# A change to a kernel

A Trainium2 kernel in raw Bass. Each change is traced through the code before it is run; then its result is given, and at the end why.

## The inputs

From the reference program:

~~~python
kernel_name = 'mk_seq_postln_d1_jaxref_r4_4725c7'
_drawn_inputs = setup_inputs
def setup_inputs(seed: int=0):
    np.random.seed(seed)
    _w = jnp.asarray
    def _L0_attn_setup():
        import jax, jax.numpy as jnp
        import numpy as np
        B, S, D, H = (4, 512, 256, 16)
        DH = D // H
        EPS = 1e-06
        def _phi(t):
            return jax.nn.elu(t) + 1.0
        key = jax.random.key(seed)
        ks = jax.random.split(key, 5)
        scale = 1.0 / np.sqrt(D)
        return {'x': jax.random.normal(ks[0], (B, S, D), dtype=jnp.float32), 'Wq': jax.random.normal(ks[1], (D, D), dtype=jnp.float32) * scale, 'Wk': jax.random.normal(ks[2], (D, D), dtype=jnp.float32) * scale, 'Wv': jax.random.normal(ks[3], (D, D), dtype=jnp.float32) * scale, 'Wo': jax.random.normal(ks[4], (D, D), dtype=jnp.float32) * scale}
    _L0_attn_in = _L0_attn_setup()
    def _L0_ffn_setup():
        import jax, jax.numpy as jnp
        import numpy as np
        EPS = 1e-05
        key = jax.random.key(seed)
        kx, kw, kb = jax.random.split(key, 3)
        B, S, K, N = (8, 2048, 256, 256)
        x = jax.random.normal(kx, (B, S, K), dtype=jnp.float32)
        W = jax.random.normal(kw, (N, K), dtype=jnp.float32) * 0.02
        weight_scale = jnp.maximum(jnp.max(jnp.abs(W), axis=1, keepdims=True) / 127.0, EPS)
        weight_int8 = jnp.clip(jnp.round(W / weight_scale), -128, 127).astype(jnp.int8)
        bias = jax.random.normal(kb, (N,), dtype=jnp.float32) * 0.01
        return {'x': x, 'weight_int8': weight_int8, 'weight_scale': weight_scale, 'bias': bias}
    _L0_ffn_in = _L0_ffn_setup()
    _d = {'L0_attn_x': _L0_attn_in['x'], 'L0_attn_Wq': _L0_attn_in['Wq'], 'L0_attn_Wk': _L0_attn_in['Wk'], 'L0_attn_Wv': _L0_attn_in['Wv'], 'L0_attn_Wo': _L0_attn_in['Wo'], 'L0_ffn_weight_int8': _L0_ffn_in['weight_int8'], 'L0_ffn_weight_scale': _L0_ffn_in['weight_scale'], 'L0_ffn_bias': _L0_ffn_in['bias']}
    _x0 = _d['L0_attn_x']
    _d['L0_attn_x'] = jax.random.normal(jax.random.fold_in(jax.random.key(seed), 1), (1, 4096, 256), dtype=_x0.dtype)
    del _x0
    return _d
def setup_inputs(seed=0):
    import zlib
    import numpy as np
    out = dict(_drawn_inputs(seed))
    spreads = {}
    factors = {'L0_attn_Wq': 6.543, 'L0_attn_Wk': 3.508, 'L0_ffn_bias': 5.853}
    for name, (base, spread) in spreads.items():
        noise = np.random.default_rng([zlib.crc32(name.encode()), seed]).standard_normal(out[name].shape)
        drawn = base * np.exp(spread * noise) if base else spread * noise
        out[name] = jnp.asarray(drawn.astype(out[name].dtype))
    for name, factor in factors.items():
        out[name] = (out[name] * factor).astype(out[name].dtype)
    return out
~~~

## The kernel

This version passes the check below. Parts that the changes do not touch are left out, as marked.

~~~python
import concourse.bass as bass
from concourse import mybir
from contextlib import ExitStack
def linear_attention_int8_ffn_kernel(nc, x, xT, wq, wk, wv, wo, w8T, w_scale, bias, out):
    fp32, fp32r, bf16, int8 = (mybir.dt.float32, mybir.dt.float32r, mybir.dt.bfloat16, mybir.dt.int8)
    ALU = mybir.AluOpType
    ACT = mybir.ActivationFunctionType
    AX = mybir.AxisListType
    P = 128
    S, D = x.shape
    T = S // P
    DK = D // P
    DH = 16
    H = D // DH
    PAIRS = H // 2
    PR = 2 * DH
    PAD = 3 * DH
    RING = 4
    BANKS = 4
    LN_EPS, DEN_EPS, SCALE_FLOOR = 1e-5, 1e-6, 1e-5
    MAGIC = 1.5 * 2.0 ** 23
    G = T // 2
    with ExitStack() as ctx:
        def sb(name, shape, dt=fp32):
            return ctx.enter_context(nc.sbuf_tensor(name, shape, dt))
        def pb(name):
            return ctx.enter_context(nc.psum_tensor(name, [P, 512], fp32))
        def sem(name):
            return ctx.enter_context(nc.semaphore(name))
        X = sb("X", [P, T * D])
        xt = [sb(f"xt{i}", [P, DK, P]) for i in range(2)]
        W = sb("W", [P, DK, 4 * D])
# ... lines 33 to 37 left out
        biasr = sb("biasr", [P, D])
        tri = sb("tri", [P, P])
        anti = sb("anti", [P, P])
        ident = sb("ident", [P, P])
# ... lines 42 to 44 left out
        eps_col = sb("eps_col", [P, 1])
        magic_col = sb("magic_col", [P, 2])
# ... lines 47 to 64 left out
        A = [sb(f"A{i}", [P, BANKS, 4, P]) for i in range(2)]
        oThi = sb("oThi", [P, DK, P], fp32r)
        oTlo = sb("oTlo", [P, DK, P], fp32r)
        xa = [sb(f"xa{i}", [P, D]) for i in range(2)]
# ... lines 69 to 73 left out
        rstd1 = sb("rstd1", [P, T])
        rowmax = sb("rowmax", [P, T])
        gmax = sb("gmax", [P, 1])
        gmax_all = sb("gmax_all", [P, 1])
        xs = sb("xs", [P, 1])
        inv_xs = sb("inv_xs", [P, 1])
        wxs = sb("wxs", [P, D])
        x1 = [sb(f"x1{i}", [P, 2 * D]) for i in range(2)]
        xv = [sb(f"xv{i}", [P, 2 * D]) for i in range(2)]
        xm = [sb(f"xm{i}", [P, 2 * D]) for i in range(2)]
        xi = [sb(f"xi{i}", [P, 2 * DK, P], bf16) for i in range(2)]
        xb = [sb(f"xb{i}", [P, 2 * D]) for i in range(2)]
        r1 = [sb(f"r1{i}", [P, 2 * D]) for i in range(2)]
        r2 = [sb(f"r2{i}", [P, 2 * D]) for i in range(2)]
        stats2 = sb("stats2", [P, 2, 6])
        mv2 = [sb(f"mv2{i}", [P, 2, 2]) for i in range(2)]
        std2 = [sb(f"std2{i}", [P, 2]) for i in range(2)]
        rstd2 = [sb(f"rstd2{i}", [P, 2]) for i in range(2)]
        shift2 = [sb(f"shift2{i}", [P, 2]) for i in range(2)]
        res = [sb(f"res{i}", [P, 2 * D]) for i in range(2)]
        QK = pb("QK")
        VP = pb("VP")
        ZS = pb("ZS")
        TA = pb("TA")
        TB = pb("TB")
        SC = [pb("SC0"), pb("SC1")]
        OY = pb("OY")
        xt_in = [sem("xt_in0"), sem("xt_in1")]
        x_in = [sem("x_in0"), sem("x_in1")]
# ... lines 103 to 143 left out
        y_done = sem("y_done")
        xa_done = sem("xa_done")
# ... lines 146 to 152 left out
        rstd1_done = sem("rstd1_done")
        rowmax_done = sem("rowmax_done")
        gmax_done = sem("gmax_done")
        gall_done = sem("gall_done")
        xs_done = sem("xs_done")
        inv_done = sem("inv_done")
        wxs_done = sem("wxs_done")
        x1_done = sem("x1_done")
        x1_odd_done = sem("x1_odd_done")
        xv_done = sem("xv_done")
        shift2_done = sem("shift2_done")
        xm_done = sem("xm_done")
        xit_done = sem("xit_done")
        xi_ready = sem("xi_ready")
        ffn_done = sem("ffn_done")
        xb_done = sem("xb_done")
        r1_done = sem("r1_done")
        r2_done = sem("r2_done")
        stats2_done = sem("stats2_done")
        mv2_done = sem("mv2_done")
        std2_done = sem("std2_done")
        rstd2_done = sem("rstd2_done")
        res_done = sem("res_done")
        stored = [sem("stored0"), sem("stored1")]
        def wait(eng, s, v):
            if not isinstance(v, int) or v > 0:
                eng.wait_ge(s, v)
        def live(t, n=T):
            return not isinstance(t, int) or 0 <= t < n
        def walk(eng, step, first, last, total, unroll):
            for n in range(first):
                step(n, n % unroll)
            with eng.Fori(first, last - unroll + 1, unroll) as n:
                for r in range(unroll):
                    step(n + r, r)
            for n in range(last, total):
                step(n, n % unroll)
        ON_ACT = (1,)
        ON_DVE = tuple(j for j in range(BANKS) if j not in ON_ACT)
        def taken(t, j):
            on, s = (ON_ACT, copied_act) if j in ON_ACT else (ON_DVE, masked_dve)
            return s, len(on) * t + on.index(j) + 1
        STEPS1 = T + 4
        STEPS2 = G + 5
        def pass1(eng, step, last=T):
            walk(eng, step, RING, last, STEPS1, RING)
        def pass2(eng, step):
            walk(eng, step, 8, G, STEPS2, 2)
        def tile_of(buf, t, n=1):
            return buf[:, bass.ds(t * D, n * D)]
        def pairs16(buf, first, n):
            v = buf[:, first:first + n, :].rearrange("p a (c e) -> p a c e", e=DH)
            return v[:, :, 0:PAD // DH:2, :]
        block = ctx.enter_context(nc.Block())
        @block.sync
        def _(sp):
            def load(n, b):
                if live(n):
                    wait(sp, x_lo, n - 1)
                    sp.dma_start(xt[b][:, :, :], xT[:, bass.ds(n * P, P)].rearrange("(k p) s -> p k s", p=P)).then_inc(xt_in[b], 16)
                    wait(sp, x_in[b], (n - b) * 8)
                    sp.dma_start(tile_of(X, n), x[bass.ds(n * P, P), :]).then_inc(x_in[b], 16)
            for i, w in enumerate((wq, wk, wv, wo)):
                sp.dma_start(W[:, :, i * D:(i + 1) * D], w.rearrange("(k p) n -> p k n", p=P)).then_inc(w_in, 16)
            load(0, 0)
            load(1, 1)
            sp.dma_start(W8[:, :, :], w8T.rearrange("(k p) n -> p k n", p=P)).then_inc(ffn_in, 16)
            sp.dma_start(wscale[:, :], w_scale).then_inc(ffn_in, 16)
            sp.dma_start(biasr[:, :], bias).then_inc(ffn_in, 16)
            with sp.Fori(2, T - 1, 2) as n:
                for b in range(2):
                    load(n + b, b)
            def store(g, b):
                h = g - 5
                if live(h, G):
                    wait(sp, res_done, 2 * h + 2)
                    sp.dma_start(out[bass.ds(h * 2 * P, 2 * P), :].rearrange("(t p) d -> p t d", p=P),
                                 res[1 - b][:, :].rearrange("p (t d) -> p t d", d=D)).then_inc(stored[1 - b], 16)
            pass2(sp, store)
            for b in range(2):
                sp.wait_ge(stored[b], 16 * (G // 2))
        @block.gpsimd
        def _(pool):
            pool.wait_ge(ones_set, 4)
            pool.affine_select(out=tri[:, :], in_=tri[:, :], compare_op=ALU.is_ge, fill=0.0, base=0,
                               pattern=[[1, P]], channel_multiplier=-1).then_inc(consts, 1)
            pool.affine_select(out=anti[:, :], in_=anti[:, :], compare_op=ALU.is_gt, fill=0.0, base=0,
                               pattern=[[-1, P]], channel_multiplier=1).then_inc(consts, 1)
            pool.affine_select(out=ident[:, :], in_=ident[:, :], compare_op=ALU.is_equal, fill=0.0, base=0,
                               pattern=[[1, P]], channel_multiplier=-1).then_inc(consts, 1)
            bm = block_mask[:, :].rearrange("p (a e) -> p a e", e=DH)
            pool.affine_select(out=bm, in_=bm, compare_op=ALU.is_ge, fill=0.0, base=0,
                               pattern=[[-DH, P // DH], [0, DH]], channel_multiplier=1).then_inc(consts, 1)
            pool.wait_ge(consts, 4)
            pool.affine_select(out=bm, in_=bm, compare_op=ALU.is_ge, fill=0.0, base=DH - 1,
                               pattern=[[DH, P // DH], [0, DH]], channel_multiplier=-1).then_inc(consts, 1)
            def step(n, r):
                split_x(n + 1, (r + 1) % 2)
                b = r % 2
                t = n - 2
                if live(t):
                    for i, j in enumerate(ON_ACT):
                        wait(pool, copied_act, len(ON_ACT) * t + i + 1)
                        a = A[b][:, j, :, :]
                        pool.tensor_tensor(a, a, tri[:, :].unsqueeze(1).broadcast_to([P, 4, P]),
                                           ALU.mult).then_inc(masked_pool, 1)
            def split_x(n, b):
                if live(n):
                    wait(pool, x_hi, n + 1)
                    wait(pool, v_done, n - 1)
                    pool.tensor_tensor(xlo[b][:, :, :], xt[b][:, :, :], xhi[b][:, :, :].bitcast(fp32),
                                       ALU.subtract).then_inc(x_lo, 1)
            split_x(0, 0)
            pass1(pool, step, T - RING)
            pool.wait_ge(gmax_done, 1)
            pool.partition_all_reduce(gmax_all[:, :], gmax[:, :], P, bass.bass_isa.ReduceOp.max).then_inc(gall_done, 1)
            def group(g, b):
                h = g - 1
                if live(h, G):
                    wait(pool, x1_done, h + 1)
                    wait(pool, x1_odd_done, h + 1)
                    wait(pool, r2_done, h - 1)
                    for i in range(2):
                        pool.tensor_tensor(xb[1 - b][:, i * D:(i + 1) * D], x1[1 - b][:, i * D:(i + 1) * D], biasr[:, :],
                                           ALU.add).then_inc(xb_done, 1)
            pass2(pool, group)
        @block.scalar
        def _(act):
            def step(n, r):
                b = r % 2
                t = n - 3
                if live(t):
                    wait(act, av_done, t + 1)
                    wait(act, y_done, t)
                    act.activation(oThi[:, :, :].rearrange("p k t -> p (k t)"), OY[:, 0:D],
                                   ACT.Copy).then_inc(ot_hi, 1)
                t = n - 1
                if live(t):
                    wait(act, kt_done, t + 1)
                    wait(act, score_done, BANKS * (t - 1))
                    act.activation(kT[1 - b][:, 0, :, :].rearrange("p k s -> p (k s)"), TA[:, 0:D],
                                   ACT.Copy).then_inc(kt_hi, 1)
                split_x(n + 1, 1 - b)
                t = n - 2
                if live(t):
                    for j in ON_ACT:
                        wait(act, score_done, BANKS * t + j + 1)
                        wait(act, av_done, t - 1)
                        act.activation(A[b][:, j, :, :].rearrange("p h t -> p (h t)"), SC[j % 2][:, :],
                                       ACT.Copy).then_inc(copied_act, 1)
                if live(n):
                    wait(act, qk_done, n + 1)
                    act.activation(neg[b][:, :], QK[:, :], ACT.Relu, scale=-1.0).then_inc(neg_done, 1)
                    wait(act, neg_done, n + 1)
                    wait(act, phi_done, n - 1)
                    act.activation(ex[b][:, :], neg[b][:, :], ACT.Exp, scale=-1.0).then_inc(exp_done, 1)
                if live(n):
                    wait(act, phi_done, n + 1)
                    wait(act, z_done, 2 * (n - 1))
                    act.activation(khl[b][:, 0, :], phi[b][:, D:2 * D], ACT.Copy).then_inc(k_hi, 1)
                if live(n):
                    wait(act, v_done, n + 1)
                    wait(act, av_done, n - RING + 1)
                    act.activation(pairs16(vpad[r], 0, PAIRS),
                                   VP[:, 0:D].rearrange("p (a c e) -> p a c e", c=2, e=DH),
                                   ACT.Copy).then_inc(v_ready, 1)
                t = n - 1
                if live(t):
                    wait(act, qt_done, t + 1)
                    wait(act, qs_done, t - RING + 1)
                    wait(act, score_done, BANKS * (t - 1))
                    src = TB[:, 0:D].rearrange("p (k t) -> p k t", k=DK)
                    act.activation(qT[(r - 1) % RING][:, :, :], src, ACT.Copy).then_inc(qt_ready, 1)
                    for odd in range(2):
                        act.activation(qThi[1 - b][:, :, odd, :], src, ACT.Copy,
                                       scale=parity[:, odd:odd + 1]).then_inc(qt_hi, 1)
            def split_x(n, b):
                if live(n):
                    wait(act, xt_in[b], (n - b) * 8 + 16)
                    wait(act, v_done, n - 1)
                    act.activation(xhi[b][:, :, :], xt[b][:, :, :], ACT.Copy).then_inc(x_hi, 1)
            split_x(0, 0)
            act.wait_ge(pads_zero, RING + 1)
            act.wait_ge(tri_ready, 3)
            pass1(act, step, T - RING)
            act.wait_ge(var_kept, T)
            act.activation(std1[:, :], var1[:, :], ACT.Sqrt, bias=eps_col[:, 0:1]).then_inc(std1_done, 1)
            def group(g, b):
                h = g - 2
                if live(h, G):
                    wait(act, xit_done, h + 1)
                    wait(act, ffn_done, h - 1)
                    wait(act, xb_done, 2 * (h + 1))
                    act.activation(xi[b][:, :, :].rearrange("p k t -> p (k t)"), [TA, TB][b][:, :], ACT.Identity,
                                   bias=magic_col[:, 1:2]).then_inc(xi_ready, 1)
                if live(g, G):
                    t = 2 * g
                    act.activation(x1[b][:, 0:D], tile_of(X, t), ACT.Copy,
                                   scale=rstd1[:, bass.ds(t, 1)]).then_inc(x1_done, 1)
                h = g - 1
                if live(h, G):
                    wait(act, x1_done, h + 1)
                    wait(act, x1_odd_done, h + 1)
                    wait(act, xm_done, h - 1)
                    act.activation(xv[1 - b][:, :], x1[1 - b][:, :], ACT.Identity,
                                   bias=magic_col[:, 0:1], scale=inv_xs[:, 0:1]).then_inc(xv_done, 1)
                h = g - 4
                if live(h, G):
                    wait(act, mv2_done, 2 * h + 2)
                    act.activation(std2[b][:, :], mv2[b][:, :, 1], ACT.Sqrt, bias=eps_col[:, 0:1]).then_inc(std2_done, 1)
                h = g - 5
                if live(h, G):
                    c = 1 - b
                    wait(act, shift2_done, h + 1)
                    wait(act, stored[c], (h - c) * 8)
                    for i in range(2):
                        act.activation(res[c][:, i * D:(i + 1) * D], r2[c][:, i * D:(i + 1) * D], ACT.Identity,
                                       bias=shift2[c][:, i:i + 1], scale=rstd2[c][:, i:i + 1]).then_inc(res_done, 1)
            act.wait_ge(rstd1_done, 1)
            pass2(act, group)
        @block.vector
        def _(dve):
            for buf in (tri, anti, ident, block_mask):
                dve.memset(buf[:, :], 1.0).then_inc(ones_set, 1)
            for buf in vpad + [state[0]]:
                dve.memset(buf[:, :, :], 0.0).then_inc(pads_zero, 1)
            dve.memset(eps_col[:, :], LN_EPS).then_inc(ones_set, 1)
            for i, v in enumerate((MAGIC, -MAGIC)):
                dve.memset(magic_col[:, i:i + 1], v).then_inc(ones_set, 1)
            dve.wait_ge(w_in, 64)
            dve.tensor_copy(Whi[:, :, :], W[:, :, :]).then_inc(w_hi, 1)
            dve.wait_ge(w_hi, 1)
            dve.tensor_tensor(Wlo[:, :, :], W[:, :, :], Whi[:, :, :].bitcast(fp32), ALU.subtract).then_inc(w_lo, 1)
            dve.wait_ge(consts, 5)
            dve.tensor_copy(tri_r[:, :], tri[:, :]).then_inc(tri_ready, 1)
            dve.tensor_copy(anti_r[:, :], anti[:, :]).then_inc(tri_ready, 1)
            dve.tensor_reduce(parity[:, :], block_mask[:, :].rearrange("p (a c e) -> p c a e", c=2, e=DH)[:, :, :, 0],
                              AX.X, ALU.add).then_inc(tri_ready, 1)
            dve.wait_ge(ffn_in, 48)
            dve.tensor_copy(Wb[:, :, :], W8[:, :, :].bitcast(int8)).then_inc(wb_ready, 1)
            dve.wait_ge(pads_zero, RING + 1)
            dve.wait_ge(ones_set, 7)
            dve.wait_ge(tri_ready, 3)
            def mask(t, b, k):
                if k in ON_ACT:
                    return
                wait(dve, score_done, BANKS * t + k + 1)
                wait(dve, av_done, t - 1)
                dve.tensor_tensor(A[b][:, k, :, :], SC[k % 2][:, :].rearrange("p (h t) -> p h t", t=P),
                                  tri[:, :].unsqueeze(1).broadcast_to([P, 4, P]),
                                  ALU.mult).then_inc(masked_dve, 1)
            def step(n, r):
                b, c = r % 2, (r + 1) % 2
# ... lines 406 to 437 left out
                if live(n - 1):
                    wait(dve, kt_hi, n)
                    dve.tensor_tensor(kT[c][:, 1, :, :].rearrange("p k s -> p (k s)"), TA[:, 0:D],
                                      kT[c][:, 0, :, :].rearrange("p k s -> p (k s)").bitcast(fp32),
                                      ALU.subtract).then_inc(kt_lo, 1)
                if live(n - 1):
                    wait(dve, den_done, n)
                    dve.tensor_scalar(den_eps[:, :], den[:, :], DEN_EPS, None, ALU.add).then_inc(den_eps_done, 1)
                if live(n - 2):
                    mask(n - 2, b, 1)
                if live(n - 1):
                    wait(dve, den_eps_done, n)
                    dve.reciprocal(rden[:, :], den_eps[:, :]).then_inc(rden_done, 1)
                t = n - 4
                if live(t):
                    wait(dve, centred, t + 1)
                    dve.tensor_scalar(var1[:, bass.ds(t, 1)], mean_var[b][:, 1:2], 0.0, None,
                                      ALU.max).then_inc(var_kept, 1)
                    dve.tensor_reduce(absmax[:, bass.ds(t, 1)], tile_of(X, t), AX.X, ALU.max,
                                      apply_absolute_value=True).then_inc(absmax_done, 1)
                if live(n - 1):
                    wait(dve, rden_done, n)
                    wait(dve, qt_done, n - 2)
                    dve.tensor_tensor(qn[c][:, :].rearrange("p (h e) -> p h e", e=DH),
                                      phi[c][:, 0:D].rearrange("p (h e) -> p h e", e=DH),
                                      rden[:, :].unsqueeze(2).broadcast_to([P, H, DH]),
                                      ALU.mult).then_inc(qn_ready, 1)
                if live(n):
                    wait(dve, exp_done, n + 1)
                    wait(dve, kv_done, n - 1)
                    dve.scalar_tensor_tensor(out=phi[b][:, :], in0=QK[:, :], scalar=1.0, in1=ex[b][:, :],
                                             op0=ALU.add, op1=ALU.max).then_inc(phi_done, 1)
                if live(n - 2):
                    mask(n - 2, b, 2)
                if live(n):
                    wait(dve, k_hi, n + 1)
                    dve.tensor_tensor(khl[b][:, 1, :], phi[b][:, D:2 * D], khl[b][:, 0, :].bitcast(fp32),
                                      ALU.subtract).then_inc(k_lo, 1)
                t = n - 3
                if live(t):
                    wait(dve, y_done, t + 1)
                    wait(dve, x_in[c], (t - c) * 8 + 16)
                    dve.tensor_tensor(xa[c][:, :], OY[:, D:2 * D], tile_of(X, t), ALU.add).then_inc(xa_done, 1)
                if live(n - 2):
                    mask(n - 2, b, 3)
                if live(n - 1):
                    for odd in range(2):
                        wait(dve, qt_hi, 2 * (n - 1) + odd + 1)
                        dve.scalar_tensor_tensor(out=qTlo[c][:, :, odd, :], in0=qT[(r - 1) % RING][:, :, :],
                                                 scalar=parity[:, odd:odd + 1],
                                                 in1=qThi[c][:, :, odd, :].bitcast(fp32),
                                                 op0=ALU.mult, op1=ALU.subtract).then_inc(qt_lo, 1)
            pass1(dve, step)
            dve.wait_ge(std1_done, 1)
            dve.reciprocal(rstd1[:, :], std1[:, :]).then_inc(rstd1_done, 1)
            dve.wait_ge(rstd1_done, 1)
            dve.wait_ge(absmax_done, T)
            dve.tensor_tensor(rowmax[:, :], absmax[:, :], rstd1[:, :], ALU.mult).then_inc(rowmax_done, 1)
            dve.wait_ge(rowmax_done, 1)
            dve.tensor_reduce(gmax[:, :], rowmax[:, :], AX.X, ALU.max).then_inc(gmax_done, 1)
            dve.wait_ge(gall_done, 1)
            dve.tensor_scalar(xs[:, :], gmax_all[:, :], 1.0 / 127.0, SCALE_FLOOR, ALU.mult, ALU.max).then_inc(xs_done, 1)
            dve.wait_ge(xs_done, 1)
            dve.reciprocal(inv_xs[:, :], xs[:, :]).then_inc(inv_done, 1)
            dve.tensor_scalar(wxs[:, :], wscale[:, :], xs[:, 0:1], None, ALU.mult).then_inc(wxs_done, 1)
            dve.wait_ge(inv_done, 1)
            dve.wait_ge(wxs_done, 1)
            def group(g, b):
                if live(g, G):
                    t = 2 * g + 1
                    wait(dve, xb_done, 2 * (g - 1))
                    wait(dve, xv_done, g - 1)
                    dve.tensor_scalar(x1[b][:, D:2 * D], tile_of(X, t), rstd1[:, bass.ds(t, 1)], None,
                                      ALU.mult).then_inc(x1_odd_done, 1)
                h = g - 3
                c = 1 - b
                if live(h, G):
                    wait(dve, ffn_done, h + 1)
                    dve.tensor_tensor(r1[c][:, :].rearrange("p (t d) -> p t d", d=D),
                                      SC[c][:, :].rearrange("p (t d) -> p t d", d=D),
                                      wxs[:, :].unsqueeze(1).broadcast_to([P, 2, D]),
                                      ALU.mult).then_inc(r1_done, 1)
                h = g - 1
                if live(h, G):
                    wait(dve, xv_done, h + 1)
                    wait(dve, xit_done, h - 1)
                    dve.tensor_scalar(xm[c][:, :], xv[c][:, :], MAGIC + 127.0, MAGIC - 128.0,
                                      ALU.min, ALU.max).then_inc(xm_done, 1)
                h = g - 3
                if live(h, G):
                    wait(dve, r1_done, h + 1)
                    wait(dve, xb_done, 2 * h + 2)
                    wait(dve, res_done, 2 * (h - 1))
                    dve.tensor_tensor(r2[c][:, :], r1[c][:, :], xb[c][:, :], ALU.add).then_inc(r2_done, 1)
                h = g - 4
                if live(h, G):
                    wait(dve, std2_done, h + 1)
                    dve.reciprocal(rstd2[b][:, :], std2[b][:, :]).then_inc(rstd2_done, 1)
                h = g - 3
                if live(h, G):
                    wait(dve, r2_done, h + 1)
                    for i in range(2):
                        dve.bn_stats(stats2[:, i, :], r2[c][:, i * D:(i + 1) * D]).then_inc(stats2_done, 1)
                    wait(dve, stats2_done, 2 * h + 2)
                h = g - 4
                if live(h, G):
                    wait(dve, rstd2_done, h + 1)
                    dve.scalar_tensor_tensor(out=shift2[b][:, :], in0=mv2[b][:, :, 0], scalar=-1.0, in1=rstd2[b][:, :],
                                             op0=ALU.mult, op1=ALU.mult).then_inc(shift2_done, 1)
                h = g - 3
                if live(h, G):
                    for i in range(2):
                        dve.bn_aggr(mv2[c][:, i, :], stats2[:, i, :]).then_inc(mv2_done, 1)
            pass2(dve, group)
        @block.tensor
        def _(pe):
            def project(b, bank, width, first):
                terms = [(xhi, Whi), (xhi, Wlo), (xlo, Whi)]
                for i, (xs_, w) in enumerate(terms):
                    for k in range(DK):
                        mm = pe.matmul(bank[:, 0:width], xs_[b][:, k, :], w[:, k, first:first + width],
                                       start=(i == 0 and k == 0), stop=(i == 2 and k == DK - 1))
                return mm
            def scores(t, b, j):
                before = taken(t, j - 2) if j >= 2 else taken(t - 1, j + 2)
                wait(pe, *before)
                r = PR * j
                for k in range(DK):
                    for i, (side, q) in enumerate(((0, qThi), (0, qTlo), (1, qThi))):
                        mm = pe.matmul(SC[j % 2][:, k * D:(k + 1) * D], kT[b][r:r + PR, side, k, :],
                                       q[b][r:r + PR, k, :, :].rearrange("p e t -> p (e t)"),
                                       start=(k == 0 and i == 0), stop=(i == 2), skip_group_check=True)
                mm.then_inc(score_done, 1)
            def values(t, b, r):
                wait(pe, masked_dve, len(ON_DVE) * (t + 1))
                wait(pe, masked_pool, len(ON_ACT) * (t + 1))
                for k in range(DK):
                    for odd in range(2):
                        for j in range(BANKS):
                            mm = pe.matmul(OY[PR * j:PR * (j + 1), k * P:(k + 1) * P],
                                           vpad[r][:, 4 * k + j, odd * DH:odd * DH + PR],
                                           A[b][:, j, 2 * k + odd, :], start=False, stop=True,
                                           tile_position=(0, PR * j), skip_group_check=True)
                mm.then_inc(av_done, 1)
            def step(n, r):
                b, c = r % 2, (r + 1) % 2
# ... lines 584 to 624 left out
                if live(t):
                    wait(pe, ot_lo, t + 1)
                    for i, (o, w) in enumerate(((oThi, Whi), (oThi, Wlo), (oTlo, Whi))):
                        for k in range(DK):
                            mm = pe.matmul(OY[:, D:2 * D], o[:, k, :], w[:, k, 3 * D:4 * D],
                                           start=(i == 0 and k == 0), stop=(i == 2 and k == DK - 1),
                                           skip_group_check=True)
                    mm.then_inc(y_done, 1)
                t = n - 1
                if live(t):
                    wait(pe, qn_ready, t + 1)
                    wait(pe, qt_hi, 2 * t)
                    for k in range(DK):
                        mm = pe.transpose(TB[:, k * P:(k + 1) * P], qn[c][:, k * P:(k + 1) * P], ident[:, :])
                    mm.then_inc(qt_done, 1)
                if live(n - 2):
                    scores(n - 2, b, 3)
                t = n - 1
                if live(t):
                    wait(pe, qz_done, t + 1)
                    for i in range(2):
                        mm = pe.matmul(ZS[:, 0:D], anti_r[:, :], khl[c][:, i, :], start=False, stop=True,
                                       skip_group_check=True)
                    mm.then_inc(z_done, 1)
                    wait(pe, v_ready, t + 1)
                    for k in range(DK):
                        mm = pe.matmul(ZS[:, D + k * P:D + (k + 1) * P], phi[c][:, D + k * P:D + (k + 1) * P],
                                       pairs16(vpad[(r - 1) % RING], 4 * k, 4), start=False, stop=True,
                                       skip_group_check=True)
                    mm.then_inc(kv_done, 1)
            pe.wait_ge(pads_zero, RING + 1)
            pe.wait_ge(w_lo, 1)
            pe.wait_ge(tri_ready, 2)
            pass1(pe, step)
            def group(g, b):
                h = g - 2
                if live(h, G):
                    wait(pe, xi_ready, h + 1)
                    wait(pe, r1_done, h - 1)
                    for i in range(2):
                        for k in range(DK):
                            mm = pe.matmul(SC[b][:, i * D:(i + 1) * D], xi[b][:, i * DK + k, :], Wb[:, k, :],
                                           start=(i == 0 and k == 0), stop=(k == DK - 1), skip_group_check=True)
                    mm.then_inc(ffn_done, 1)
                h = g - 1
                if live(h, G):
                    wait(pe, xm_done, h + 1)
                    wait(pe, xi_ready, h - 1)
                    for j in range(2 * DK):
                        mm = pe.transpose([TA, TB][1 - b][:, j * P:(j + 1) * P], xm[1 - b][:, j * P:(j + 1) * P], ident[:, :])
                    mm.then_inc(xit_done, 1)
            pe.wait_ge(wb_ready, 1)
            pass2(pe, group)
def kernel(L0_attn_x, L0_attn_Wq, L0_attn_Wk, L0_attn_Wv, L0_attn_Wo,
           L0_ffn_weight_int8, L0_ffn_weight_scale, L0_ffn_bias):
    import numpy as np
    import concourse.bacc as bacc
    from concourse import mybir
    from concourse.bass_utils import run_bass_kernel_spmd
    x = np.ascontiguousarray(L0_attn_x)
    batch, s, d = x.shape
    x = x.reshape(batch * s, d)
    arrays = {
        "x": x,
        "xT": np.ascontiguousarray(x.T),
        "wq": np.ascontiguousarray(L0_attn_Wq),
        "wk": np.ascontiguousarray(L0_attn_Wk),
        "wv": np.ascontiguousarray(L0_attn_Wv),
        "wo": np.ascontiguousarray(L0_attn_Wo),
        "w8T": np.ascontiguousarray(np.asarray(L0_ffn_weight_int8).T).view(np.int32),
        "w_scale": np.ascontiguousarray(np.broadcast_to(np.asarray(L0_ffn_weight_scale).reshape(1, d), (128, d))),
        "bias": np.ascontiguousarray(np.broadcast_to(np.asarray(L0_ffn_bias).reshape(1, d), (128, d))),
    }
    nc = bacc.Bacc("TRN2", target_bir_lowering=False, num_devices=1)
    args = [nc.dram_tensor(f"in_{k}", a.shape, mybir.dt.from_np(a.dtype), kind="ExternalInput").ap()
            for k, a in arrays.items()]
    out = nc.dram_tensor("out", (batch * s, d), mybir.dt.float32, kind="ExternalOutput").ap()
    linear_attention_int8_ffn_kernel(nc, *args, out)
    r = run_bass_kernel_spmd(nc, [{f"in_{k}": a for k, a in arrays.items()}], core_ids=[0])
    return r.results[0]["out"].reshape(batch, s, d)
~~~

## The check

Each version is built for the chip and then run in the instruction-level simulator with its race detector on. The run must end, and the outputs must be finite and agree with the reference within bounds. A version can fail by a data race, a semaphore race, a deadlock, NaN or inf, wrong values, a read of memory that it has not written, or a refusal by the build. The simulator fills memory that was never written with NaN and refuses most reads of bytes that still belong to an earlier tile.

## Change 1, to the kernel above

~~~diff
--- before.py
+++ after.py
@@ -78,13 +78,13 @@
         xs = sb("xs", [P, 1])
         inv_xs = sb("inv_xs", [P, 1])
         wxs = sb("wxs", [P, D])
-        x1 = [sb(f"x1{i}", [P, 2 * D]) for i in range(2)]
+        rinv = sb("rinv", [P, T])
         xv = [sb(f"xv{i}", [P, 2 * D]) for i in range(2)]
         xm = [sb(f"xm{i}", [P, 2 * D]) for i in range(2)]
         xi = [sb(f"xi{i}", [P, 2 * DK, P], bf16) for i in range(2)]
-        xb = [sb(f"xb{i}", [P, 2 * D]) for i in range(2)]
-        r1 = [sb(f"r1{i}", [P, 2 * D]) for i in range(2)]
-        r2 = [sb(f"r2{i}", [P, 2 * D]) for i in range(2)]
+        ff = [sb(f"ff{i}", [P, 2 * D]) for i in range(2)]
+        ffx = [sb(f"ffx{i}", [P, 2 * D]) for i in range(2)]
+        r2 = [sb(f"r2{i}", [P, 2 * D]) for i in range(RING)]
         stats2 = sb("stats2", [P, 2, 6])
         mv2 = [sb(f"mv2{i}", [P, 2, 2]) for i in range(2)]
         std2 = [sb(f"std2{i}", [P, 2]) for i in range(2)]
@@ -157,16 +157,16 @@
         xs_done = sem("xs_done")
         inv_done = sem("inv_done")
         wxs_done = sem("wxs_done")
-        x1_done = sem("x1_done")
-        x1_odd_done = sem("x1_odd_done")
-        xv_done = sem("xv_done")
+        rinv_done = sem("rinv_done")
+        xv_even_done = sem("xv_even_done")
+        xv_odd_done = sem("xv_odd_done")
         shift2_done = sem("shift2_done")
         xm_done = sem("xm_done")
         xit_done = sem("xit_done")
         xi_ready = sem("xi_ready")
         ffn_done = sem("ffn_done")
-        xb_done = sem("xb_done")
-        r1_done = sem("r1_done")
+        ff_done = sem("ff_done")
+        ffx_done = sem("ffx_done")
         r2_done = sem("r2_done")
         stats2_done = sem("stats2_done")
         mv2_done = sem("mv2_done")
@@ -193,11 +193,11 @@
             on, s = (ON_ACT, copied_act) if j in ON_ACT else (ON_DVE, masked_dve)
             return s, len(on) * t + on.index(j) + 1
         STEPS1 = T + 4
-        STEPS2 = G + 5
+        STEPS2 = G + 6
         def pass1(eng, step, last=T):
             walk(eng, step, RING, last, STEPS1, RING)
         def pass2(eng, step):
-            walk(eng, step, 8, G, STEPS2, 2)
+            walk(eng, step, 2 * RING, G, STEPS2, RING)
         def tile_of(buf, t, n=1):
             return buf[:, bass.ds(t * D, n * D)]
         def pairs16(buf, first, n):
@@ -222,12 +222,13 @@
             with sp.Fori(2, T - 1, 2) as n:
                 for b in range(2):
                     load(n + b, b)
-            def store(g, b):
-                h = g - 5
-                if live(h, G):
+            def store(g, r):
+                h = g - 6
+                if live(h, G):
+                    c = r % 2
                     wait(sp, res_done, 2 * h + 2)
                     sp.dma_start(out[bass.ds(h * 2 * P, 2 * P), :].rearrange("(t p) d -> p t d", p=P),
-                                 res[1 - b][:, :].rearrange("p (t d) -> p t d", d=D)).then_inc(stored[1 - b], 16)
+                                 res[c][:, :].rearrange("p (t d) -> p t d", d=D)).then_inc(stored[c], 16)
             pass2(sp, store)
             for b in range(2):
                 sp.wait_ge(stored[b], 16 * (G // 2))
@@ -266,15 +267,21 @@
             pass1(pool, step, T - RING)
             pool.wait_ge(gmax_done, 1)
             pool.partition_all_reduce(gmax_all[:, :], gmax[:, :], P, bass.bass_isa.ReduceOp.max).then_inc(gall_done, 1)
-            def group(g, b):
-                h = g - 1
-                if live(h, G):
-                    wait(pool, x1_done, h + 1)
-                    wait(pool, x1_odd_done, h + 1)
-                    wait(pool, r2_done, h - 1)
-                    for i in range(2):
-                        pool.tensor_tensor(xb[1 - b][:, i * D:(i + 1) * D], x1[1 - b][:, i * D:(i + 1) * D], biasr[:, :],
-                                           ALU.add).then_inc(xb_done, 1)
+            def group(g, r):
+                if live(g, G):
+                    wait(pool, xv_even_done, g + 1)
+                    wait(pool, xv_odd_done, g + 1)
+                    wait(pool, xit_done, g - 1)
+                h = g - 4
+                if live(h, G):
+                    wait(pool, res_done, 2 * (h - RING + 1))
+                    wait(pool, ffx_done, 2 * h + 2)
+                    pool.tensor_tensor(r2[r][:, :].rearrange("p (t d) -> p t d", d=D),
+                                       ffx[r % 2][:, :].rearrange("p (t d) -> p t d", d=D),
+                                       biasr[:, :].unsqueeze(1).broadcast_to([P, 2, D]), ALU.add).then_inc(r2_done, 1)
+                if live(g, G):
+                    pool.tensor_scalar(xm[r % 2][:, :], xv[r % 2][:, :], MAGIC + 127.0, MAGIC - 128.0,
+                                       ALU.min, ALU.max).then_inc(xm_done, 1)
             pass2(pool, group)
         @block.scalar
         def _(act):
@@ -337,38 +344,32 @@
             pass1(act, step, T - RING)
             act.wait_ge(var_kept, T)
             act.activation(std1[:, :], var1[:, :], ACT.Sqrt, bias=eps_col[:, 0:1]).then_inc(std1_done, 1)
-            def group(g, b):
+            def group(g, r):
+                b = r % 2
+                if live(g, G):
+                    wait(act, xm_done, g - 1)
+                    act.activation(xv[b][:, 0:D], tile_of(X, 2 * g), ACT.Identity, bias=magic_col[:, 0:1],
+                                   scale=rinv[:, bass.ds(2 * g, 1)]).then_inc(xv_even_done, 1)
                 h = g - 2
                 if live(h, G):
                     wait(act, xit_done, h + 1)
                     wait(act, ffn_done, h - 1)
-                    wait(act, xb_done, 2 * (h + 1))
                     act.activation(xi[b][:, :, :].rearrange("p k t -> p (k t)"), [TA, TB][b][:, :], ACT.Identity,
                                    bias=magic_col[:, 1:2]).then_inc(xi_ready, 1)
-                if live(g, G):
-                    t = 2 * g
-                    act.activation(x1[b][:, 0:D], tile_of(X, t), ACT.Copy,
-                                   scale=rstd1[:, bass.ds(t, 1)]).then_inc(x1_done, 1)
-                h = g - 1
-                if live(h, G):
-                    wait(act, x1_done, h + 1)
-                    wait(act, x1_odd_done, h + 1)
-                    wait(act, xm_done, h - 1)
-                    act.activation(xv[1 - b][:, :], x1[1 - b][:, :], ACT.Identity,
-                                   bias=magic_col[:, 0:1], scale=inv_xs[:, 0:1]).then_inc(xv_done, 1)
-                h = g - 4
-                if live(h, G):
+                h = g - 5
+                if live(h, G):
+                    c = 1 - b
                     wait(act, mv2_done, 2 * h + 2)
-                    act.activation(std2[b][:, :], mv2[b][:, :, 1], ACT.Sqrt, bias=eps_col[:, 0:1]).then_inc(std2_done, 1)
-                h = g - 5
-                if live(h, G):
-                    c = 1 - b
+                    act.activation(std2[c][:, :], mv2[c][:, :, 1], ACT.Sqrt, bias=eps_col[:, 0:1]).then_inc(std2_done, 1)
+                h = g - 6
+                if live(h, G):
                     wait(act, shift2_done, h + 1)
-                    wait(act, stored[c], (h - c) * 8)
+                    wait(act, stored[b], (h - b) * 8)
                     for i in range(2):
-                        act.activation(res[c][:, i * D:(i + 1) * D], r2[c][:, i * D:(i + 1) * D], ACT.Identity,
-                                       bias=shift2[c][:, i:i + 1], scale=rstd2[c][:, i:i + 1]).then_inc(res_done, 1)
-            act.wait_ge(rstd1_done, 1)
+                        act.activation(res[b][:, i * D:(i + 1) * D], r2[(r - 6) % RING][:, i * D:(i + 1) * D],
+                                       ACT.Identity, bias=shift2[b][:, i:i + 1],
+                                       scale=rstd2[b][:, i:i + 1]).then_inc(res_done, 1)
+            act.wait_ge(rinv_done, 1)
             pass2(act, group)
         @block.vector
         def _(dve):
@@ -469,15 +470,15 @@
                                              op0=ALU.add, op1=ALU.max).then_inc(phi_done, 1)
                 if live(n - 2):
                     mask(n - 2, b, 2)
+                t = n - 3
+                if live(t):
+                    wait(dve, y_done, t + 1)
+                    wait(dve, x_in[c], (t - c) * 8 + 16)
+                    dve.tensor_tensor(xa[c][:, :], OY[:, D:2 * D], tile_of(X, t), ALU.add).then_inc(xa_done, 1)
                 if live(n):
                     wait(dve, k_hi, n + 1)
                     dve.tensor_tensor(khl[b][:, 1, :], phi[b][:, D:2 * D], khl[b][:, 0, :].bitcast(fp32),
                                       ALU.subtract).then_inc(k_lo, 1)
-                t = n - 3
-                if live(t):
-                    wait(dve, y_done, t + 1)
-                    wait(dve, x_in[c], (t - c) * 8 + 16)
-                    dve.tensor_tensor(xa[c][:, :], OY[:, D:2 * D], tile_of(X, t), ALU.add).then_inc(xa_done, 1)
                 if live(n - 2):
                     mask(n - 2, b, 3)
                 if live(n - 1):
@@ -499,55 +500,52 @@
             dve.tensor_scalar(xs[:, :], gmax_all[:, :], 1.0 / 127.0, SCALE_FLOOR, ALU.mult, ALU.max).then_inc(xs_done, 1)
             dve.wait_ge(xs_done, 1)
             dve.reciprocal(inv_xs[:, :], xs[:, :]).then_inc(inv_done, 1)
+            dve.wait_ge(inv_done, 1)
+            dve.tensor_scalar(rinv[:, :], rstd1[:, :], inv_xs[:, 0:1], None, ALU.mult).then_inc(rinv_done, 1)
             dve.tensor_scalar(wxs[:, :], wscale[:, :], xs[:, 0:1], None, ALU.mult).then_inc(wxs_done, 1)
-            dve.wait_ge(inv_done, 1)
+            dve.wait_ge(rinv_done, 1)
             dve.wait_ge(wxs_done, 1)
-            def group(g, b):
+            def group(g, r):
+                b = r % 2
+                c = 1 - b
                 if live(g, G):
-                    t = 2 * g + 1
-                    wait(dve, xb_done, 2 * (g - 1))
-                    wait(dve, xv_done, g - 1)
-                    dve.tensor_scalar(x1[b][:, D:2 * D], tile_of(X, t), rstd1[:, bass.ds(t, 1)], None,
-                                      ALU.mult).then_inc(x1_odd_done, 1)
+                    wait(dve, xm_done, g - 1)
+                    dve.tensor_scalar(xv[b][:, D:2 * D], tile_of(X, 2 * g + 1), rinv[:, bass.ds(2 * g + 1, 1)], MAGIC,
+                                      ALU.mult, ALU.add).then_inc(xv_odd_done, 1)
                 h = g - 3
-                c = 1 - b
                 if live(h, G):
                     wait(dve, ffn_done, h + 1)
-                    dve.tensor_tensor(r1[c][:, :].rearrange("p (t d) -> p t d", d=D),
+                    dve.tensor_tensor(ff[c][:, :].rearrange("p (t d) -> p t d", d=D),
                                       SC[c][:, :].rearrange("p (t d) -> p t d", d=D),
                                       wxs[:, :].unsqueeze(1).broadcast_to([P, 2, D]),
-                                      ALU.mult).then_inc(r1_done, 1)
-                h = g - 1
-                if live(h, G):
-                    wait(dve, xv_done, h + 1)
-                    wait(dve, xit_done, h - 1)
-                    dve.tensor_scalar(xm[c][:, :], xv[c][:, :], MAGIC + 127.0, MAGIC - 128.0,
-                                      ALU.min, ALU.max).then_inc(xm_done, 1)
+                                      ALU.mult).then_inc(ff_done, 1)
+                h = g - 5
+                if live(h, G):
+                    wait(dve, std2_done, h + 1)
+                    wait(dve, ff_done, h + 3)
+                    dve.reciprocal(rstd2[c][:, :], std2[c][:, :]).then_inc(rstd2_done, 1)
                 h = g - 3
                 if live(h, G):
-                    wait(dve, r1_done, h + 1)
-                    wait(dve, xb_done, 2 * h + 2)
-                    wait(dve, res_done, 2 * (h - 1))
-                    dve.tensor_tensor(r2[c][:, :], r1[c][:, :], xb[c][:, :], ALU.add).then_inc(r2_done, 1)
+                    wait(dve, ff_done, h + 1)
+                    for i in range(2):
+                        dve.scalar_tensor_tensor(out=ffx[c][:, i * D:(i + 1) * D], in0=tile_of(X, 2 * h + i),
+                                                 scalar=rstd1[:, bass.ds(2 * h + i, 1)], in1=ff[c][:, i * D:(i + 1) * D],
+                                                 op0=ALU.mult, op1=ALU.add).then_inc(ffx_done, 1)
                 h = g - 4
-                if live(h, G):
-                    wait(dve, std2_done, h + 1)
-                    dve.reciprocal(rstd2[b][:, :], std2[b][:, :]).then_inc(rstd2_done, 1)
-                h = g - 3
                 if live(h, G):
                     wait(dve, r2_done, h + 1)
                     for i in range(2):
-                        dve.bn_stats(stats2[:, i, :], r2[c][:, i * D:(i + 1) * D]).then_inc(stats2_done, 1)
+                        dve.bn_stats(stats2[:, i, :], r2[r][:, i * D:(i + 1) * D]).then_inc(stats2_done, 1)
                     wait(dve, stats2_done, 2 * h + 2)
+                h = g - 5
+                if live(h, G):
+                    wait(dve, rstd2_done, h + 1)
+                    dve.scalar_tensor_tensor(out=shift2[c][:, :], in0=mv2[c][:, :, 0], scalar=-1.0, in1=rstd2[c][:, :],
+                                             op0=ALU.mult, op1=ALU.mult).then_inc(shift2_done, 1)
                 h = g - 4
                 if live(h, G):
-                    wait(dve, rstd2_done, h + 1)
-                    dve.scalar_tensor_tensor(out=shift2[b][:, :], in0=mv2[b][:, :, 0], scalar=-1.0, in1=rstd2[b][:, :],
-                                             op0=ALU.mult, op1=ALU.mult).then_inc(shift2_done, 1)
-                h = g - 3
-                if live(h, G):
                     for i in range(2):
-                        dve.bn_aggr(mv2[c][:, i, :], stats2[:, i, :]).then_inc(mv2_done, 1)
+                        dve.bn_aggr(mv2[b][:, i, :], stats2[:, i, :]).then_inc(mv2_done, 1)
             pass2(dve, group)
         @block.tensor
         def _(pe):
@@ -656,23 +654,25 @@
             pe.wait_ge(w_lo, 1)
             pe.wait_ge(tri_ready, 2)
             pass1(pe, step)
-            def group(g, b):
+            def group(g, r):
+                b = r % 2
+                c = 1 - b
+                h = g - 1
+                if live(h, G):
+                    wait(pe, xm_done, h + 1)
+                    wait(pe, xi_ready, h - 1)
+                    for j in range(2 * DK):
+                        mm = pe.transpose([TA, TB][c][:, j * P:(j + 1) * P], xm[c][:, j * P:(j + 1) * P], ident[:, :])
+                    mm.then_inc(xit_done, 1)
                 h = g - 2
                 if live(h, G):
                     wait(pe, xi_ready, h + 1)
-                    wait(pe, r1_done, h - 1)
+                    wait(pe, ff_done, h - 1)
                     for i in range(2):
                         for k in range(DK):
                             mm = pe.matmul(SC[b][:, i * D:(i + 1) * D], xi[b][:, i * DK + k, :], Wb[:, k, :],
                                            start=(i == 0 and k == 0), stop=(k == DK - 1), skip_group_check=True)
                     mm.then_inc(ffn_done, 1)
-                h = g - 1
-                if live(h, G):
-                    wait(pe, xm_done, h + 1)
-                    wait(pe, xi_ready, h - 1)
-                    for j in range(2 * DK):
-                        mm = pe.transpose([TA, TB][1 - b][:, j * P:(j + 1) * P], xm[1 - b][:, j * P:(j + 1) * P], ident[:, :])
-                    mm.then_inc(xit_done, 1)
             pe.wait_ge(wb_ready, 1)
             pass2(pe, group)
 def kernel(L0_attn_x, L0_attn_Wq, L0_attn_Wk, L0_attn_Wv, L0_attn_Wo,
~~~

### Trace

1. Diff in order.
 - Buffers: `x1`, `xb`, `r1` go; `rinv` [P,T], `ff`, `ffx` come in; `r2` grows to 4 slots.
 - Semaphores: `rinv_done`, `xv_even_done`, `xv_odd_done`, `ff_done`, `ffx_done` replace five.
 - `STEPS2` becomes G+6, and pass2 walks with unroll 4.
 - SP: store takes h=g-6 from `res[c]`.
 - Pool: waits, `r2` for g-4, `xm` for g.
 - ACT: `xv` even half for g, `xi` for g-2, `std2` for g-5, `res` for g-6, and the wait on `rinv_done`.
 - DVE pass 1: the `xa` block moves ahead of `khl` low.
 - DVE before pass 2: `rinv` is computed.
 - DVE pass 2: `xv` odd, `ff`, `rstd2`, `ffx`, `bn_stats`, `shift2`, `bn_aggr`.
 - PE: transposes move ahead of the FFN matmuls.

2. Sizes: S=4096, T=32, G=16, D=256. The walk gives unrolled steps 0..7, `Fori(8, 13, 4)` with n=8 and 12 (steps 8..15), then steps 16..21. Since n is a multiple of 4, r equals g mod 4 everywhere. The last store is h=21-6=15. Coverage is complete.

3. Space: four pairs of 2 KiB buffers were in `x1`, `xb`, `r1`, `r2` (16 KiB). The new `ff`, `ffx` and four `r2` slots take 8 buffers of 2 KiB, also 16 KiB. `rinv` adds 128 bytes. The growth is small.

4. Is `rinv` written before it is read? `dve.wait_ge(inv_done, 1)` precedes its write, and `rstd1_done` was awaited earlier. ACT has `act.wait_ge(rinv_done, 1)`, and DVE waits for it too. Both engines therefore start after the statistics and `absmax_done` T, so X is final.

5. Does the moved `xa` block in pass 1 create a cycle? It waits on `y_done` for t=n-3 before producing `k_lo` for n. The printed PE consumer of `khl` at step n uses tile n-1, whose `k_lo` came at DVE step n-1. PE lines 584 to 624 are left out, so nothing is claimed about waits there. DVE's own `den_done` n wait, earlier in the same step, concerns tile n-1 only. Nothing printed closes a cycle here.

6. `xv` and `xm` slots. At g=2, ACT and DVE write `xv[0]` after `xm_done` 1, which is the read of group 0. Pool writes `xm[0]` after `xit_done` 1, the transpose of group 0. RAW is held by `xv_even_done` g+1 and `xv_odd_done` g+1. Both halves are ordered. The Pool `tensor_scalar` has only SBUF operands, so the no-PSUM rule is respected.

7. PE order. At g=5, xit(4) waits `xm_done` 5 and `xi_ready` 3; then ffn(3) waits `xi_ready` 4 and `ff_done` 2. Pool's xm(4) sits behind r2(0), which needs `ffx_done` 2, which comes from ffn(0) at PE step 2. The needed work is always from earlier PE steps, so the new PE order does not lock. TA/TB reuse is guarded by `xi_ready` h-1, and SC reuse by `ff_done` h-1.

8. `ff` and `ffx` slots. ffx(h) at DVE step h+3 overwrites group h-2, which Pool read for r2(h-2). DVE step h+2 waited `r2_done` for group h-2 (value h-1) before its `bn_stats`. That closes the `ffx` reuse. Since Pool waited `ffx_done` 2(h-2)+2 before that read, ffx(h-2) had also finished reading `ff`. Both reuses are ordered transitively.

9. `r2` ring. r2(h) goes into slot r=(h+4)%4=h%4. ACT reads `r2[(r - 6) % RING]` at g=h+6, which is (h)%4. Reuse waits `res_done` 2(h-3), meaning group h-4 is fully normalised. At h=4 the value is 2. The indices agree.

10. `stats2` and `mv2`. bn_stats(h) at step h+4 follows `std2_done` for group h-1 at the same step, and std2(h-1) followed `mv2_done` 2h, so bn_aggr(h-1) has read `stats2`. The `mv2` slot of group h-2 was read by ACT before the awaited `std2_done` and by shift2(h-2). That DVE reader ran at step h+3. Its completion is covered by the printed DVE wait on `stats2_done` 2h+2 at step h+4, before bn_aggr(h): that count is raised by bn_stats(h), issued on the same queue after shift2(h-2), and VectorE is strict FIFO per the Trainium skill's page on PSUM.

11. `rstd2[c]` reuse: rstd2(h) at DVE step h+5 overwrites the scale read by res(h-2), issued on ACT at step h+4. The old `wait(dve, res_done, 2 * (h - 1))` went away. What remains is `std2_done` h+1, incremented by an ACT instruction issued after that res. The Trainium skill's PSUM page calls ScalarE's queue strict FIFO; whether a later completion covers an earlier read rests on that. A race here is a weak possibility. The same holds for `shift2[c]`.

12. The new line in the rstd2 block: `wait(dve, ff_done, h + 3)` with h=g-5. Who supplies that count? `ff_done` has one increment, on the single `tensor_tensor` of the ff block, taken when `live(g-3, G)`. After that block at step g the count is g-2=h+3.
 - First trip: g=5, h=0, wait 3; ff(0), ff(1), ff(2) are issued. Met.
 - Middle trip: g=12, h=7, wait 10; ff(0..9). Met.
 - g=15, h=10, wait 13; ff(0..12). Met.
 - g=18, h=13, wait 16; ff(15) was just issued. Met.
 - g=19, h=14, wait 17; ff for h=16 is not live.

13. Is the target at g=19 really emitted? Step 19 belongs to `range(last, total)`, so g is a Python int; `live(14, 16)` is true, and `wait` emits `wait_ge(ff_done, 17)`. The total of `ff_done` increments is one for each group 0..15, that is 16. The name is new in this change, so the omitted unchanged lines do not increment it. The count stays at 16.

14. Consequences: DVE stops at step 19 before rstd2(14). ACT step 20 waits `shift2_done` 15, which never comes. SP then waits `res_done` 30, and the final `stored` totals of 128 on each side are not reached.

15. Remaining indices: at g=6, `stored[b]` with h=0 waits 0; at g=8, h=2, b=0 waits 16, one store in that slot. At g=9, h=3, b=1 waits 16. The store uses c=r%2, the parity of h. These agree.

16. Weighing: the DVE wait for 17 against 16 increments is certain on every schedule. The reuse of `rstd2`/`shift2` behind ACT's queue order is only a possible race and comes earlier in time, but FIFO execution makes it unlikely to be reported. The forecast is a hang in the tail of pass 2, at g=19.

Verdict before the run: it deadlocks (chance of passing: 2 in 100).

### Result

The version deadlocked.

~~~text
DeadlockException: Deadlock detected!
simulate(): machine quiescent with 9 timeline(s) still parked — deadlock:
  The program has branches, so an instruction said to be still to come may never run.
  Core 0: DVE is stuck at I-1960 (Reciprocal, kernel.py:526): ff_done (Sem169) is 16 and must be >= 17. Everything found on this core that adds to it has run; DVE I-1943 (TensorTensor, kernel.py:518) is the last in program order.
  Core 0: ACT is stuck at I-1014 (Activation, kernel.py:363): mv2_done (Sem173) is 30 and must be >= 32. DVE I-1967 (BNStatsAggregate, kernel.py:548) would add 1, but comes 5 instructions after I-1960, where DVE is stuck; 1 more instruction would add to it.
  Core 0: PL is stuck at I-2943 (EventSemaphore, just after kernel.py:279): barrier_Pool_Activation_PE_DVE_SP_gather (Sem96) is 1 and must be >= 4. SP I-2940 (Drain, just after kernel.py:230) would add 1, but comes 4 instructions after I-188, where SP is stuck; 2 more instructions would add to it.
  Core 0: SP is stuck at I-188 (DMACopy, kernel.py:230): res_done (Sem176) is 28 and must be >= 30. ACT I-1017 (Activation, kernel.py:369) would add 1, but comes 2 instructions after I-1014, where ACT is stuck; 3 more instructions would add to it.
  Core 0: PE is stuck at I-2937 (EventSemaphore, just after kernel.
~~~

## Trying a fix

Steps 12 and 13 found it: DVE's Reciprocal wants `ff_done` 17, while 16 is the final count. The ACT, SP and Pool lines wait behind it; PE's is cut. For live groups the `ffx` block repeats that wait, so removing this one supplies everything needed.

~~~diff
--- before.py
+++ after.py
@@ -523,5 +523,4 @@
                 if live(h, G):
                     wait(dve, std2_done, h + 1)
-                    wait(dve, ff_done, h + 3)
                     dve.reciprocal(rstd2[c][:, :], std2[c][:, :]).then_inc(rstd2_done, 1)
                 h = g - 3
~~~

The reciprocal needs only `std2_done`, whose 16 increments meet its last wait of 16; `mv2_done` then reaches 32 and `res_done` 32. Removing the wait leaves `rstd2` and `shift2` reuse ordered by `std2_done`, which ACT raises after the earlier `res` reads. The kernel already relies on such queue order where DVE reads `qT` after `qt_hi`. A hidden race or wrong value in the tail remains possible but unlikely; no buffer grows. Chance of passing: 90 in 100.

The patched version passed the check.

The run confirms that no wait above its semaphore's total is left and that nothing hidden behind the stop fails; it does not show the version on a chip, where it was not run. The patch cures the fault and gives up no order that the data need: the reciprocal does not touch `ff`, and `ffx`, which reads it, still asks for the same count. The forecast's `qT` example rests partly on DVE's left-out lines, where a wait on `qt_ready` may stand.

## Why change 1 failed

The rule comes from the code's arithmetic: a wait above a semaphore's final total is met on no schedule. Before the change, the reciprocal block waited only for `std2_done`, with a count and an increment for the same group h, so the tail could not ask for a group that does not exist. A chip would hang too (not run); the Trainium skill's page on debugging hangs names unsatisfiable waits as a cause.

The trace in hindsight. The forecast before the first run was right, and steps 12 and 13 decided it.

Step 14 is false in "ACT step 20 waits `shift2_done` 15". In that step the `std2` block, with h=15, comes first, so ACT stops there and does not reach the `shift2_done` wait.

Step 5 rested partly on left-out lines. Pass 1 ran to its end, so the moved `xa` block makes no deadlock.

Step 11's doubt about `rstd2` and `shift2` applies to the patched version too, whose `std2_done` wait is the same. The check reported no race there, which settles nothing about the chip.

To carry over. When a wait in a software-pipelined loop is put under a block with a different group offset, compute its value at the last live step of that block and compare it with the semaphore's total number of increments.
